# A change to a kernel

A Trainium2 kernel in raw Bass. Each change is traced through the code before it is run; then its result is given, and at the end why.

## The inputs

From the reference program:

~~~python
kernel_name = 'mk_metaformer_d2_conv_nhwc256_r2_0e1d6f'
~~~

The reference program's inputs, by name, type and shape:

~~~text
x: float32 [4, 32, 32, 128]
L0_conv_v_w: float32 [128, 256]
L0_conv_v_b: float32 [256]
L0_conv_qd_w: float32 [128, 144]
L0_conv_qd_b: float32 [144]
L0_conv_qs_w: float32 [128, 72]
L0_conv_qw_w: float32 [128, 72]
L0_conv_qw_b: float32 [72]
L0_conv_out_w: float32 [256, 128]
L0_conv_out_b: float32 [128]
L0_conv_prior: float32 [1, 1, 1, 1, 9, 2]
L0_conv_dscale: float32 [1, 1, 1, 8, 1, 1]
L0_ffn_gate_w: float32 [128, 8]
L0_ffn_gate_b: float32 [8]
L0_ffn_w1: float32 [8, 128, 512]
L0_ffn_b1: float32 [8, 512]
L0_ffn_w2: float32 [8, 512, 128]
L0_ffn_b2: float32 [8, 128]
L1_conv_Wqkv: float32 [128, 384]
L1_conv_bqkv: float32 [384]
L1_conv_rpb: float32 [8, 13, 13]
L1_conv_Wproj: float32 [128, 128]
L1_conv_bproj: float32 [128]
L1_ffn_gate_w: float32 [128, 8]
L1_ffn_gate_b: float32 [8]
L1_ffn_w1: float32 [8, 128, 512]
L1_ffn_b1: float32 [8, 512]
L1_ffn_w2: float32 [8, 512, 128]
L1_ffn_b2: float32 [8, 128]
~~~

## The kernel

This version passes the check below. Parts that the changes do not touch are left out, as marked.

~~~python
from contextlib import ExitStack
import numpy as np
import concourse.bass as bass
from concourse import mybir
ALU = mybir.AluOpType
ACT = mybir.ActivationFunctionType
AX = mybir.AxisListType
F32 = mybir.dt.float32
I32 = mybir.dt.int32
U32 = mybir.dt.uint32
P = 128
B, H, W, D = 4, 32, 32, 128
TILE_ROWS = P // W
TB = H // TILE_ROWS
NT = B * TB
G, C, K = 8, 32, 9
# ... lines 17 to 23 left out
PATCHES = H * W + PADM
MAX_SCALE = 6.0
CORNER_AT = [0, 1, W, W + 1]
VW, OFFW = G * C, GK * 4
# ... lines 28 to 33 stand in the diff
NB = W // BLK
KW = BLK + WIN - 1
KK = KW * KW
HALO = WIN // 2
PH = H + 2 * HALO
RING = 1
# ... lines 40 to 46 stand in the diff
    def __init__(self, sem, names):
        self.sem, self.names, self.at = sem, names.split(), 0
    def begin(self, eng, begun=0):
        eng.sem_inc(self.sem, (2 + begun) * len(self.names))
    def step(self, name):
        assert self.names[self.at] == name, (self.names[self.at], name)
        self.at = (self.at + 1) % len(self.names)
        return self.sem, 1
    def done(self, name, turn):
        return self.sem, turn * len(self.names) + (2 * len(self.names) + self.names.index(name) + 1)
    def all(self, turn):
        return self.done(self.names[-1], turn)
class Landed:
    def __init__(self, sem, dmas=1, ahead=1):
        self.sem, self.dmas, self.ahead = sem, dmas, ahead
    def begin(self, eng, begun=0):
        eng.sem_inc(self.sem, 16 * self.dmas * (self.ahead + begun))
    def one(self):
        return self.sem, 16
    def through(self, turn):
# ... lines 67 to 73 stand in the diff
            return ctx.enter_context(nc.sbuf_tensor(name, shape, dt))
        def sem(name):
            return ctx.enter_context(nc.semaphore(name))
# ... lines 77 to 80 left out
        X = sb("X", [P, NT, D])
        ident = sb("ident", [P, P])
        tri = sb("tri", [P, P])
        ones = sb("ones", [P, P])
# ... lines 85 to 87 left out
        heads = sb("heads", [P, NH])
        dec = sb("dec", [P, E])
# ... lines 90 to 96 left out
        w1 = [sb(f"w1_{n}", [D, E, F]) for n in range(2)]
        w2 = [sb(f"w2_{n}", [P, E * FC, D]) for n in range(2)]
        b1 = [sb(f"b1_{n}", [P, E * FC]) for n in range(2)]
        b2 = [sb(f"b2_{n}", [E, D]) for n in range(2)]
        gw = [sb(f"gw_{n}", [D, E]) for n in range(2)]
        gb = [sb(f"gb_{n}", [P, E]) for n in range(2)]
        taken = [sb(f"taken_{n}", [P, E]) for n in range(2)]
# ... lines 104 to 107 left out
        bias = sb("bias", [P, 3, 3, KK])
# ... lines 109 to 119 left out
        summed_T = sb("summed_T", [P, 2, P])
        st_m, mv_m, sd_m, rs_m = sb("st_m", [P, 6]), sb("mv_m", [P, 2]), sb("sd_m", [P, 2]), sb("rs_m", [P, 1])
# ... lines 122 to 135 stand in the diff
        soft = sb("soft", [P, 4, NB])
        turns = sb("turns", [P, 1024])
# ... lines 138 to 144 stand in the diff
        arena = sb("arena", [P, 4 * D + VW + OFFW + 17 * GK])
        cut = [0]
# ... lines 147 to 160 left out
        zeros = got[:, 0, 0:PATCHES]
        Z = [bank("Z0"), bank("Z1")]
        Y = bank("Y")
        M = bank("M")
        N = [bank("N0"), bank("N1")]
        CV = bank("CV")
        held = bank("held")
        tents_at, weights_at = 0, (K - 1) * W
        RB = [CV, M]
# ... lines 170 to 174 left out
        const_in = sem("const_in")
# ... lines 176 to 179 left out
        values_out = Landed(sem("values_out"), CORNERS)
        v_out = Landed(sem("v_out"), TILE_ROWS)
        v_in = Landed(sem("v_in"), KW)
# ... lines 183 to 188 stand in the diff
        place_v = Steps(sem("place_v"), "xn offs e1 sig off pos clamp spot spotw int flt "
                        "above floor frac frac0 in0 in1 w0 w1 wy wq flc lin rank")
        place_s = Steps(sem("place_s"), "xT exp")
        place_t = Steps(sem("place_t"), "xT offs")
        dense_v = Steps(sem("dense_v"), "apart weigh last m0 m1 m2 m3 m4 m5 m6 m7 m8")
        dense_s = Steps(sem("dense_s"), "abs tent s0 s1 out")
# ... lines 195 to 197 left out
        first_s = Steps(sem("first_s"), " ".join(f"xT{t}" for t in ts))
        first_t = Steps(sem("first_t"), " ".join([f"xT{t}" for t in ts] + [f"vals{t}" for t in ts]))
        measured = sem("measured")
        gath_g = Steps(sem("gath_g"), "c0 c1")
        conv_v = Steps(sem("conv_v"), "hold " + " ".join(f"m{q} r{q}" for q in range(NQ)) + " add")
        conv_t = Steps(sem("conv_t"), "T proj")
# ... lines 204 to 212 stand in the diff
        qkv_s = Steps(sem("qkv_s"), "std xT")
        qkv_t = Steps(sem("qkv_t"), "xT qkv")
        att_v = Steps(sem("att_v"), "qbd s0 s1 max neg rsum norm o1 add")
        att_s = Steps(sem("att_s"), "exp p0 p1 o0")
        att_t = Steps(sem("att_t"), "s0 s1 p0 p1 o proj")
        passed = sem("passed")
        block = ctx.enter_context(nc.Block())
        def slots(eng, conv, route, experts, close, qkv, attend, values, places, dense):
            def slot(i, u1, u0, u0_before, ends, qk, att, e1, val=True, place=True, final=False):
                last = NT - 1
                placed = place if not isinstance(i, int) else 0 < i <= NT - PLEAD
                tents = not final
                def beside_second(e):
# ... lines 226 to 258 stand in the diff
                        if ends:
                            route("logits", 0, i - 1, u0_before)
                        if qk:
                            qkv("turn", i - 2)
                        if placed:
                            places("corners", i - 1 + PLEAD)
                        if val:
# ... lines 266 to 348 stand in the diff
                    for e in range(E):
                        beside_second(e)
                if ends:
                    experts(u0, 0, i - 1, beside_first)
# ... lines 353 to 361 left out
            for i in range(NT - PLEAD, NT):
                slot(i, i * 2 - 5, i * 2 - 4, i * 2 - 6, True, True, True, True, val=False, place=False,
                     final=i == NT - 1)
            last = NT - 1
# ... lines 366 to 385 stand in the diff
                    attend("queries", last - 2, last - 1, last)
                if e == 6:
                    attend("scores", last - 2)
                if e == 7:
                    attend("weights", last - 2)
            def beside_1(e):
# ... lines 392 to 394 left out
                if e == 1:
                    qkv("stats", last, u)
                    attend("values", last - 2)
                if e == 2:
# ... lines 399 to 427 stand in the diff
                    attend("queries", last, last, last)
                if e == 4:
# ... lines 430 to 466 stand in the diff
            experts(u + 3, 1, last - 1, beside_3)
            experts(u + 4, 1, last, beside_4)
            close(u + 4, 1, last)
        CONSTS = PLACE_CONSTS = 0
        @block.sync
        def _(sp):
# ... lines 473 to 491 left out
            PLACE_CONSTS = 16 * len(place_loads)
# ... lines 493 to 500 left out
            for t in range(LEAD):
                sp.wait_ge(*first_v.done(f"vals{t}", 0))
                n0, m0 = t // TB * G, (t % TB) * P
                for q, at in enumerate(CORNER_AT):
                    dst = pv[n0:n0 + G, m0 + PADM - at:m0 + PADM - at + P, q * C:(q + 1) * C]
                    sp.dma_start(dst.rearrange("g m c -> m g c"),
# ... lines 507 to 513 stand in the diff
                (bq[:, :], bqkv[0:2 * D].rearrange("(n p) -> p n", p=P)),
                (bv[:, :], bqkv[2 * D:3 * D].partition_broadcast(P)),
                (bias[:, :, :, :], c_mask),
# ... lines 517 to 527 left out
            CONSTS = 16 * len(loads)
# ... lines 529 to 629 left out
        def _(v):
# ... lines 631 to 660 left out
                    v.tensor_scalar(sg, sg, 1.0, None, ALU.add).then_inc(*s("e1"))
# ... lines 662 to 793 left out
            v.memset(ones[:, :], 1.0).then_inc(setup, 1)
            for n in range(2):
                v.memset(taken[n][:, :], 0.0).then_inc(setup, 1)
            measure(LEAD, NT, 2 * LEAD + 3)
            for part in PLACES:
# ... lines 799 to 804 stand in the diff
                v.tensor_scalar(wp[:, h, :], wp[:, 0, :], heads[:, h:h + 1], None, ALU.mult).then_inc(setup, 1)
            v.wait_ge(rpb_in, 16 * BLK * BLK)
            bt = bias[:, :, :, :].rearrange("p t j k -> p (t j) k")
            v.tensor_tensor(bt, bt, prob[:, 0:1, :].to_broadcast([P, 9, KK]), ALU.add).then_inc(setup, 1)
            v.wait_ge(setup, 7 + NH)
            def conv(part, t, placed=None):
# ... lines 811 to 829 left out
                if part == "project":
                    xt = X[:, bass.ds(t, 1), :].rearrange("p o d -> p (o d)")
                    v.wait_ge(*conv_t.done("proj", t))
                    v.tensor_tensor(xt, CV[:, 256:384], xt, ALU.add).then_inc(*s("add"))
# ... lines 834 to 840 stand in the diff
                    v.bn_stats(st_m[:, :], xt).then_inc(*s("stats"))
                    v.wait_ge(*d("stats", t))
# ... lines 843 to 852 left out
                if part == "logits":
                    v.wait_ge(*route_t[n].done("lg", t))
                    v.tensor_tensor(lg, RB[n][:, 128:136], gb[n][:, :], ALU.add).then_inc(*s("lg"))
# ... lines 856 to 858 left out
                    v.tensor_scalar(small[n][:, 1:2], small[n][:, 0:1], -1.0, None, ALU.mult).then_inc(*s("neg"))
                    v.scalar_tensor_tensor(out=eqd, in0=lg, scalar=small[n][:, 0:1], in1=dec[:, :],
                                           op0=ALU.is_equal, op1=ALU.mult).then_inc(*s("eqd"))
                    v.wait_ge(*d("eqd", t))
# ... lines 863 to 872 stand in the diff
                        .then_inc(*s("taken"))
# ... lines 874 to 907 stand in the diff
                v.tensor_tensor(clip, clip, finite, ALU.mult).then_inc(*s("fpart"))
                v.tensor_scalar(hi, acc[:, :], BIGGEST, None, ALU.is_gt).then_inc(*s("hi"))
                v.wait_ge(*d("hi", u))
                v.scalar_tensor_tensor(out=hi, in0=acc[:, :], scalar=-BIGGEST, in1=hi,
                                       op0=ALU.is_lt, op1=ALU.subtract).then_inc(*s("sign"))
                v.tensor_tensor(xt, xt, clip, ALU.add).then_inc(*s("x1"))
# ... lines 914 to 916 left out
            def qkv(part, t, u=None, before=None):
# ... lines 918 to 946 left out
            def attend(part, t, after=None, looked=None):
# ... lines 948 to 977 left out
                if part == "values":
                    v.wait_ge(*att_t.done("o", t))
                    v.tensor_copy(OT_of[:, :, 1, :], N[1][:, :].rearrange("p (g w) -> p g w", g=NH * BLK)).then_inc(*s("o1"))
                if part == "project":
                    xt = X[:, bass.ds(t, 1), :].rearrange("p o d -> p (o d)")
                    v.wait_ge(*att_t.done("proj", t))
                    v.tensor_tensor(xt, N[0][:, 0:D], xt, ALU.add).then_inc(*s("add"))
# ... lines 985 to 991 stand in the diff
                    a.wait_ge(*val_t.done("xT", t))
                    a.activation(xt_p, CV[:, 0:P], ACT.Copy).then_inc(*val_s.step("xT"))
            def places(part, t, before=None):
# ... lines 995 to 1001 left out
            def dense(part, t, ks=(), before=None):
                s = dense_s.step
                if part == "apart":
                    a.wait_ge(*dense_v.done("apart", t))
                    flat = tent[:, :, :, :].rearrange("p a k w -> p (a k w)")
                    a.activation(flat, flat, ACT.Abs).then_inc(*s("abs"))
                    a.wait_ge(*dense_s.done("abs", t))
                    a.activation(flat, flat, ACT.Relu, scale=-1.0, bias=1.0).then_inc(*s("tent"))
                if part == "copy":
                    for k in range(2):
                        a.wait_ge(*dense_t.done("k8", t))
                        a.wait_ge(*dense_t.done("look", t - 1))
                        a.activation(spread[:, 4 * k:4 * k + 4, :].rearrange("p c q -> p (c q)"), N[k][:, :],
                                     ACT.Copy).then_inc(*s(f"s{k}"))
                if part == "look":
                    a.wait_ge(*dense_t.done("look", t))
                    a.wait_ge(*conv_t.done("T", t - 1))
                    a.activation(summed[:, DG * C:VW], N[0][:, 0:C], ACT.Copy).then_inc(*s("out"))
# ... lines 1020 to 1023 left out
            for t in range(LEAD):
                a.wait_ge(*first_t.done(f"xT{t}", 0))
                a.activation(first_xt[:, t, :], ALL[t % len(ALL)][:, 384:512], ACT.Copy)\
                    .then_inc(*first_s.step(f"xT{t}"))
            for part in PLACES:
                places(part, 0)
            measure(LEAD, NT, 2 * LEAD + 3)
# ... lines 1031 to 1060 stand in the diff
                    a.wait_ge(*(exp_t.done(f"y{e - 2}", u) if e >= 2 else exp_t.done(f"y{e + 6}", u - 1)))
                    for c in range(FC):
                        ins = a.activation(hid[:, e % 2, c, :], Z[e % 2][:, c * P:(c + 1) * P], ACT.Relu,
                                           bias=b1[n][:, e * FC + c:e * FC + c + 1])
# ... lines 1065 to 1072 left out
            def qkv(part, t, u=None, before=None):
                s = qkv_s.step
                if part == "stats":
                    a.wait_ge(*qkv_v.done("eps", t))
                    a.activation(sd_q[:, 1:2], sd_q[:, 0:1], ACT.Sqrt).then_inc(*s("std"))
                if part == "turn":
                    a.wait_ge(*qkv_t.done("xT", t))
                    a.activation(xt_q[:, :], M[:, 0:P], ACT.Copy).then_inc(*s("xT"))
            def attend(part, t, after=None, looked=None):
                s = att_s.step
                if part == "scores":
                    a.wait_ge(*att_v.done("neg", t))
                    for j in range(NB):
                        ins = a.activation(prob[:, j, :], prob[:, j, :], ACT.Exp, bias=soft[:, 1, j:j + 1],
                                           accum_out=soft[:, 2, j:j + 1])
                    ins.then_inc(*s("exp"))
                if part == "turn":
                    for k in range(2):
                        a.wait_ge(*att_t.done(f"p{k}", t))
                        a.activation(PT[0:KK, 4 * k:4 * k + 4, :].rearrange("p j q -> p (j q)"), N[k][0:KK, :],
                                     ACT.Copy).then_inc(*s(f"p{k}"))
                if part == "values":
                    a.wait_ge(*att_t.done("o", t))
                    a.activation(OT_of[:, :, 0, :], N[0][:, :].rearrange("p (g w) -> p g w", g=NH * BLK), ACT.Copy)\
                        .then_inc(*s("o0"))
            slots(a, conv, route, experts, close, qkv, attend, values, places, dense)
        @block.tensor
        def _(pe):
            for s in (first_t, place_t, dense_t, conv_t, *route_t, exp_t, qkv_t, att_t):
                s.begin(pe)
            def values(part, t, before=None):
                s = val_t.step
                if part == "turn":
# ... lines 1106 to 1112 stand in the diff
                    pe.matmul(CV[:, P:P + VW], xt_p, wv[:, :], start=True, stop=True).then_inc(*s("vals"))
            def places(part, t, before=None):
                s = place_t.step
                if part == "turn":
# ... lines 1117 to 1123 stand in the diff
                    pe.matmul(CV[:, 0:OFFW], xt_o, wo[:, :], start=True, stop=True).then_inc(*s("offs"))
            def dense(part, t, ks=(), before=None):
                s = dense_t.step
                if part == "sum":
                    for k in ks:
                        pe.wait_ge(*dense_v.done(f"m{k}", t))
                        if k == 0:
                            pe.wait_ge(*dense_s.done("out", t - 1))
                            if before is not None:
                                pe.wait_ge(*att_v.done("add", before))
                        for c in range(TB):
                            ins = pe.matmul(N[c // 4][:, (c % 4) * P:(c % 4 + 1) * P],
                                            made[:, k % MADE, c * P:(c + 1) * P], ident[:, :],
                                            start=(k == 0 and c % 4 == 0), stop=(k == K - 1 and c % 4 == 3))
                        ins.then_inc(*s(f"k{k}"))
                if part == "look":
                    pe.wait_ge(*dense_s.done("s1", t))
                    for c in range(TB):
                        ins = pe.matmul(N[0][:, 0:C], spread[:, c, :],
                                        v_dense[:, bass.ds(t // TB * TB + c, 1), :].rearrange("p o c -> p (o c)"),
                                        start=(c == 0), stop=(c == TB - 1))
                    ins.then_inc(*s("look"))
# ... lines 1146 to 1152 left out
            for t in range(LEAD):
# ... lines 1154 to 1156 left out
                pe.matmul(ALL[t % len(ALL)][:, 0:VW], first_xt[:, t, :], wv[:, :], start=True, stop=True)\
                    .then_inc(*first_t.step(f"vals{t}"))
            pe.wait_ge(place_in, PLACE_CONSTS)
            pe.wait_ge(*first_v.all(0))
# ... lines 1161 to 1173 stand in the diff
                    ins.then_inc(*s("T"))
                if part == "project":
                    pe.wait_ge(*conv_s.done("T", t))
                    pe.matmul(CV[:, 256:384], ones[0:1, :], rows[:, 0, :], start=True, stop=False)
                    pe.matmul(CV[:, 256:384], summed_T[:, 0, :], ow[:, 0, :], start=False, stop=False)
                    pe.matmul(CV[:, 256:384], summed_T[:, 1, :], ow[:, 1, :], start=False, stop=True)\
                        .then_inc(*s("proj"))
            def route(part, n, t, freed=None, after=None):
                s = route_t[n].step
# ... lines 1183 to 1225 stand in the diff
                    if e + 1 < E:
                        up(e + 1)
# ... lines 1228 to 1230 left out
                pass
            def qkv(part, t, u=None, before=None):
# ... lines 1233 to 1239 stand in the diff
                    for n in range(2):
                        pe.matmul(M[:, (n + 1) * P:(n + 2) * P], wqkv[:, n * D:(n + 1) * D], xt_q[:, :],
                                  start=True, stop=True)
                    pe.matmul(M[:, 384:512], xt_q[:, :], wqkv[:, 2 * D:3 * D], start=True, stop=True)\
                        .then_inc(*s("qkv"))
            def attend(part, t, after=None, looked=None):
                s = att_t.step
                if part == "queries":
# ... lines 1248 to 1252 left out
                    for j in range(NB):
                        ins = pe.matmul(N[j // 4][:, (j % 4) * P:(j % 4) * P + KK],
# ... lines 1255 to 1273 left out
                if part == "project":
# ... lines 1275 to 1277 left out
                    for h in range(NH):
                        ins = pe.matmul(N[0][:, 0:D], OT[:, h, :], wp[:, h, :], start=False, stop=(h == NH - 1))
                    ins.then_inc(*s("proj"))
            slots(pe, conv, route, experts, close, qkv, attend, values, places, dense)
def constants():
# ... lines 1283 to 1292 left out
    for at, blocks in ((q // BLK, (0, 1, TB - 1)), (q % BLK, (0, 1, NB - 1))):
        first = np.array([4 * k for k in blocks])
        key = first[None, :, None] - HALO + a[None, None, :]
# ... lines 1296 to 1302 stand in the diff
        "c_dec": np.broadcast_to(np.arange(E, 0, -1).astype(f), (P, E)).copy(),
        "c_mask": np.where(mask, f(0), f(-1e30)).astype(f).reshape(P, 3, 3, KK),
    }
CONV = ["v_w", "v_b", "qd_w", "qd_b", "qs_w", "qw_w", "qw_b", "out_w", "out_b", "prior", "dscale"]
MOE = ["gate_w", "gate_b", "w1", "b1", "w2", "b2"]
ATT = ["Wqkv", "bqkv", "rpb", "Wproj", "bproj"]
def program(nc, aps, out):
# ... lines 1310 to 1316 stand in the diff
    nc = bacc.Bacc("TRN2", target_bir_lowering=False, num_devices=1)
    arrays, aps = {}, {}
    for name, a in {**{k: np.asarray(v) for k, v in inputs.items()}, **constants()}.items():
        a = np.ascontiguousarray(a)
        arrays[f"in_{name}"] = a
        aps[name] = nc.dram_tensor(f"in_{name}", a.shape, mybir.dt.from_np(a.dtype), kind="ExternalInput").ap()
# ... lines 1323 to 1326 left out
~~~

## The check

Each version is built for the chip and then run in the instruction-level simulator with its race detector on. The run must end, and the outputs must be finite and agree with the reference within bounds. A version can fail by a data race, a semaphore race, a deadlock, NaN or inf, wrong values, a read of memory that it has not written, or a refusal by the build. The simulator fills memory that was never written with NaN and refuses most reads of bytes that still belong to an earlier tile. The race detector takes semaphore waits and drains, with what follows from them, as order. Queue order serves between TensorE's matmuls and transposes, except in the row-tile case below; on another engine it does not order a compute instruction's write after an earlier compute instruction's read, whatever the distance. It also counts as data races, when nothing orders them, two engines on one PSUM bank and 32-partition quadrant, reads included; two matmuls from different row tiles of one tiling mode into one bank and quadrant; and two Pool instructions in which different Q7 cores both read or both write the same 16 partitions, the cores being counted from each operand's start partition. A wait on an engine's compute instruction covers its earlier compute instructions. Most reads of SBUF or PSUM bytes last written under another tensor's name are refused, padding included.

## Change 1, to the kernel above

~~~diff
--- before.py
+++ after.py
@@ -28,6 +28,8 @@
 E, F = 8, 512
 FC = F // P
 CAPACITY = -(-5 * B * H * W // (4 * E))
+SPARE = 96
+OFF_LIMITS = -1e30
 BIGGEST = float(np.finfo(np.float32).max)
 NH, HD, WIN = 8, 16, 7
 BLK = 4
@@ -40,7 +42,7 @@
 QRING = 4
 LEAD = TB + 1
 PLEAD = 2
-SRING = 4
+SRING = 2
 MADE = 3
 PLACES = ("norm", "turn", "offsets", "places", "corners")
 class Steps:
@@ -67,7 +69,7 @@
         return self.sem, turn * (16 * self.dmas) + (1 + self.ahead) * 16 * self.dmas
 def build(nc, x, v_w, v_b, qd_w, qd_b, qs_w, qw_w, qw_b, out_w, out_b, prior, dscale,
           moe_weights, Wqkv, bqkv, rpb, Wproj, bproj,
-          c_ident, c_tri, c_iota, c_pos, c_base, c_heads, c_dec, c_mask, out):
+          c_ident, c_tri, c_iota, c_pos, c_base, c_heads, c_dec, c_mask, c_shift, out):
     ctx = ExitStack()
     with ctx:
         def sb(name, shape, dt=F32):
@@ -122,14 +124,15 @@
         st_q, mv_q, sd_q, rs_q = sb("st_q", [P, 6]), sb("mv_q", [P, 2]), sb("sd_q", [P, 2]), sb("rs_q", [P, 1])
         xn_q, xt_q = sb("xn_q", [P, D]), sb("xt_q", [D, P])
         xn_m = [sb(f"xn_m{n}", [P, D]) for n in range(2)]
-        xt_m = [sb(f"xt_m{n}", [D, P]) for n in range(2)]
+        xt_m = [sb(f"xt_m{n}", [D, E, P]) for n in range(2)]
         route_b = [sb(f"route{n}", [P, 7, E]) for n in range(2)]
         small = [sb(f"small{n}", [P, 6]) for n in range(2)]
-        gate_T = [sb(f"gate_T{n}", [E, P]) for n in range(2)]
-        share = [sb(f"share{n}", [P, D]) for n in range(2)]
+        hot_T = [sb(f"hot_T{n}", [E, P]) for n in range(2)]
+        cold_T = [sb(f"cold_T{n}", [E, P]) for n in range(2)]
         hid = sb("hid", [P, 2, FC, P])
         acc = sb("acc", [P, D])
         fin = sb("fin", [P, 3, D])
+        shift = fin[:, :, :].rearrange("p k d -> p (k d)")
         QT = sb("QT", [P, QRING, NB, BLK * BLK])
         KT = sb("KT", [P, RING * PH, PH])
         vt = sb("vt", [P, D])
@@ -138,7 +141,7 @@
         qbd = turns[:, :].rearrange("p (j h q) -> p j h q", j=NB, h=NH)
         spread = turns[:, :].rearrange("p (c q) -> p c q", c=TB)
         PT = sb("PT", [P, NB, P])[:, :, :]
-        OT = sb("OT", [P, NH, P])[:, :, :]
+        OT = PT
         OT_of = OT.rearrange("p h (a k w) -> p (h a) k w", a=BLK, k=2)
         vwin = sb("vwin", [P, NB, D])[:, :, :]
         prob = sb("prob", [P, NB, KK])[:, :, :]
@@ -183,6 +186,8 @@
         y_out = Landed(sem("y_out"))
         got_q = [Landed(sem(f"got_{q}"), QJ, ahead=0) for q in range(NQ)]
         setup = sem("setup")
+        shifted_t, shifted_s = sem("shifted_t"), sem("shifted_s")
+        masked = [Landed(sem(f"masked{n}")) for n in range(2)]
         val_v = Steps(sem("val_v"), "xn vals dense")
         val_s = Steps(sem("val_s"), "xT")
         val_t = Steps(sem("val_t"), "xT vals")
@@ -204,9 +209,9 @@
         conv_s = Steps(sem("conv_s"), "T")
         route_v = [Steps(sem(f"route{n}_v"), "stats aggr eps rstd xn lg max neg eqd first hot rsum pos taken "
                          "kept gate") for n in range(2)]
-        route_s = [Steps(sem(f"route{n}_s"), "std xT exp gT b2") for n in range(2)]
-        route_t = [Steps(sem(f"route{n}_t"), "xT lg cum gT b2") for n in range(2)]
-        exp_v = Steps(sem("exp_v"), "a0 a1 a2 a3 a4 a5 a6 a7 fin clip fpart hi sign x1 x2")
+        route_s = [Steps(sem(f"route{n}_s"), "std xT exp hot cold") for n in range(2)]
+        route_t = [Steps(sem(f"route{n}_t"), "xT lg cum") for n in range(2)]
+        exp_v = Steps(sem("exp_v"), "sum fin clip fpart hi sign x1 x2")
         exp_s = Steps(sem("exp_s"), "h0 h1 h2 h3 h4 h5 h6 h7")
         exp_t = Steps(sem("exp_t"), "z0 z1 y0 z2 y1 z3 y2 z4 y3 z5 y4 z6 y5 z7 y6 y7")
         qkv_v = Steps(sem("qkv_v"), "stats aggr eps rstd xn q k v")
@@ -226,33 +231,30 @@
                     if e == 0:
                         if qk:
                             close(u0_before, 0, i - 2)
-                        if e1:
-                            route("gate", 1, i - 4)
                         if ends:
                             conv("turn", i - 1, i - 1 + PLEAD if placed else last)
+                        dense("make", i, range(5, 6))
+                        dense("sum", i, range(4, 5))
                     if e == 1:
                         if ends:
                             conv("project", i - 1)
                             route("stats", 0, i - 1)
-                        if e1:
-                            route("gate_T", 1, i - 4)
-                        dense("make", i, range(0, 2))
+                        dense("make", i, range(6, 8))
+                        dense("sum", i, range(5, 6))
                     if e == 2:
                         if qk:
                             qkv("stats", i - 2, u0_before)
                         if ends:
                             route("norm", 0, i - 1)
-                        if e1:
-                            route("share", 1, i - 4)
-                        dense("sum", i, range(0, 2), i - 4 if att else None)
-                        dense("make", i, range(2, 4))
+                        dense("make", i, range(8, 9))
+                        dense("sum", i, range(6, 8))
                     if e == 3:
                         if ends:
                             route("turn", 0, i - 1, u0_before)
                         if qk:
                             qkv("norm", i - 2)
-                        dense("sum", i, range(2, 4))
-                        dense("make", i, range(4, 5))
+                        dense("sum", i, range(8, 9))
+                        dense("copy", i)
                         if placed:
                             places("places", i - 1 + PLEAD)
                     if e == 4:
@@ -266,83 +268,95 @@
                             values("norm", i + LEAD)
                         if place:
                             places("norm", i + PLEAD)
-                        dense("sum", i, range(4, 5))
-                        dense("make", i, range(5, 7))
+                        dense("look", i)
                     if e == 5:
                         if ends:
                             route("gate", 0, i - 1)
                         if qk:
                             qkv("project", i - 2)
-                        dense("sum", i, range(5, 7))
-                        dense("make", i, range(7, 9))
+                        conv(0, i)
                     if e == 6:
                         if ends:
-                            route("gate_T", 0, i - 1)
-                        conv(0, i)
-                        dense("sum", i, range(7, 9))
-                        dense("copy", i)
+                            route("count", 0, i - 1)
+                        if att:
+                            attend("queries", i - 3, i - 2, i)
+                        conv(1, i)
                     if e == 7:
-                        if ends:
-                            route("share", 0, i - 1)
-                        conv(1, i)
-                        dense("look", i)
+                        if att:
+                            attend("scores", i - 3)
                 def beside_first(e):
                     if e == 0:
                         if e1:
                             close(u1, 1, i - 4)
                         if att:
-                            attend("queries", i - 3, i - 2, i)
+                            attend("weights", i - 3)
                         if val:
                             values("turn", i + LEAD, i - 1 if ends else None)
                         conv(2, i)
                     if e == 1:
                         if att:
-                            attend("scores", i - 3)
+                            attend("turn", i - 3)
                         if val:
                             values("values", i + LEAD)
                         conv(3, i)
                     if e == 2:
                         if att:
-                            attend("weights", i - 3)
+                            attend("values", i - 3)
                         if place:
                             places("turn", i + PLEAD, (i + LEAD if val else last, i - 1))
                         conv(4, i)
+                        if tents:
+                            dense("apart", i + 1)
                     if e == 3:
                         if att:
-                            attend("turn", i - 3)
+                            attend("project", i - 3)
+                            route("stats", 1, i - 3)
                         if place:
                             places("offsets", i + PLEAD)
-                        conv(5, i)
+                        if tents:
+                            dense("weigh", i + 1)
+                            dense("make", i + 1, range(0, 1))
+                        if final:
+                            conv(5, i)
                     if e == 4:
                         if att:
-                            attend("values", i - 3)
+                            route("norm", 1, i - 3)
+                            route("turn", 1, i - 3, u1, i - 2)
+                        if not final:
+                            conv(5, i)
+                        if tents:
+                            dense("sum", i + 1, range(0, 1), i - 3 if att else None)
                         if final:
                             conv(6, i)
                     if e == 5:
                         if att:
-                            attend("project", i - 3)
-                            route("stats", 1, i - 3)
+                            route("logits", 1, i - 3, u1)
+                        if tents:
+                            dense("make", i + 1, range(1, 3))
                         if final:
                             conv("turn", i, last)
                     if e == 6:
                         if att:
-                            route("norm", 1, i - 3)
-                            route("turn", 1, i - 3, u1, i - 2)
+                            route("gate", 1, i - 3)
+                        if not final:
+                            conv(6, i)
                         if tents:
-                            dense("apart", i + 1)
+                            dense("make", i + 1, range(3, 4))
+                            dense("sum", i + 1, range(1, 3))
                         if final:
                             conv("project", i)
                             route("stats", 0, i)
                     if e == 7:
                         if att:
-                            route("logits", 1, i - 3, u1)
-                        if not final:
-                            conv(6, i)
+                            route("count", 1, i - 3)
                         if tents:
-                            dense("weigh", i + 1)
+                            dense("make", i + 1, range(4, 5))
+                            dense("sum", i + 1, range(3, 4))
                         if final:
                             route("norm", 0, i)
                             route("turn", 0, i, u0)
+                            route("logits", 0, i, u0)
+                            route("gate", 0, i)
                 if e1:
                     experts(u1, 1, i - 4, beside_second)
                 else:
@@ -366,20 +380,14 @@
             u = 2 * NT - 5
             def beside_0(e):
                 if e == 0:
+                    route("count", 0, last)
                     close(u - 1, 0, last - 1)
-                    route("gate", 1, last - 3)
-                    route("logits", 0, last, u - 1)
                 if e == 1:
                     qkv("stats", last - 1, u - 1)
-                    route("gate_T", 1, last - 3)
-                    route("gate", 0, last)
                 if e == 2:
                     qkv("norm", last - 1)
-                    route("share", 1, last - 3)
-                    route("gate_T", 0, last)
                 if e == 3:
                     qkv("turn", last - 1)
-                    route("share", 0, last)
                 if e == 4:
                     qkv("project", last - 1)
                 if e == 5:
@@ -399,29 +407,28 @@
                     qkv("norm", last)
                     attend("project", last - 2)
                 if e == 3:
+                    qkv("turn", last, None, last - 3)
                     route("stats", 1, last - 2)
-                    qkv("turn", last, None, last - 3)
                 if e == 4:
+                    qkv("project", last)
                     route("norm", 1, last - 2)
-                    qkv("project", last)
                 if e == 5:
+                    route("turn", 1, last - 2, u + 1, last)
                     attend("queries", last - 1, last, last)
                 if e == 6:
-                    route("turn", 1, last - 2, u + 1, last)
+                    route("logits", 1, last - 2, u + 1)
                     attend("scores", last - 1)
                 if e == 7:
-                    route("logits", 1, last - 2, u + 1)
+                    route("gate", 1, last - 2)
                     attend("weights", last - 1)
             def beside_2(e):
                 if e == 0:
                     close(u + 1, 1, last - 3)
-                    route("gate", 1, last - 2)
+                    route("count", 1, last - 2)
                     attend("turn", last - 1)
                 if e == 1:
-                    route("gate_T", 1, last - 2)
                     attend("values", last - 1)
                 if e == 2:
-                    route("share", 1, last - 2)
                     attend("project", last - 1)
                 if e == 3:
                     route("stats", 1, last - 1)
@@ -430,37 +437,33 @@
                     route("norm", 1, last - 1)
                     attend("scores", last)
                 if e == 5:
+                    route("turn", 1, last - 1, u + 2, last)
                     attend("weights", last)
                 if e == 6:
-                    route("turn", 1, last - 1, u + 2, last)
+                    route("logits", 1, last - 1, u + 2)
                     attend("turn", last)
                 if e == 7:
-                    route("logits", 1, last - 1, u + 2)
+                    route("gate", 1, last - 1)
                     attend("values", last)
             def beside_3(e):
                 if e == 0:
                     close(u + 2, 1, last - 2)
-                    route("gate", 1, last - 1)
+                    route("count", 1, last - 1)
                     attend("project", last)
                 if e == 1:
-                    route("gate_T", 1, last - 1)
+                    route("stats", 1, last)
                 if e == 2:
-                    route("share", 1, last - 1)
-                    route("stats", 1, last)
-                if e == 3:
                     route("norm", 1, last)
+                if e == 5:
+                    route("turn", 1, last, u + 3, last)
                 if e == 6:
-                    route("turn", 1, last, u + 3, last)
+                    route("logits", 1, last, u + 3)
                 if e == 7:
-                    route("logits", 1, last, u + 3)
+                    route("gate", 1, last)
             def beside_4(e):
                 if e == 0:
                     close(u + 3, 1, last - 1)
-                    route("gate", 1, last)
-                if e == 1:
-                    route("gate_T", 1, last)
-                if e == 2:
-                    route("share", 1, last)
+                    route("count", 1, last)
             experts(u, 0, last, beside_0)
             experts(u + 1, 1, last - 3, beside_1)
             experts(u + 2, 1, last - 2, beside_2)
@@ -507,7 +510,7 @@
                                  first_vs[:, t, :].rearrange("p (g c) -> p g c", g=G)).then_inc(first_out, 16)
             sp.dma_start(X[:, LEAD:NT, :], xv[:, LEAD:NT, :]).then_inc(x_in[1], 16)
             loads = [
-                (heads[:, :], c_heads), (dec[:, :], c_dec), (tri[:, :], c_tri),
+                (heads[:, :], c_heads), (dec[:, :], c_dec), (shift[:, 0:P + 1], c_shift), (tri[:, :], c_tri),
                 (ow[:, :, :], out_w.rearrange("(n p) d -> p n d", p=P)),
                 (rows[:, 0, :], out_b.unsqueeze(0)), (rows[:, 1, :], bproj.unsqueeze(0)),
                 (wqkv[:, :], Wqkv), (wp[:, 0, :], Wproj),
@@ -799,6 +802,7 @@
                 places(part, 1)
             dense("apart", 0)
             dense("weigh", 0)
+            dense("make", 0, range(0, 5))
             v.wait_ge(const_in, CONSTS)
             for h in range(NH - 1, -1, -1):
                 v.wait_ge(setup, 6 + (NH - 1 - h))
@@ -834,7 +838,7 @@
             def route(part, n, t, freed=None, after=None):
                 d, s = route_v[n].done, route_v[n].step
                 xt = X[:, bass.ds(t, 1), :].rearrange("p o d -> p (o d)")
-                lg, eqd, hot, ps, kept, gate = (route_b[n][:, k, :] for k in range(6))
+                lg, eqd, hot, ps, kept = (route_b[n][:, k, :] for k in range(5))
                 if part == "stats":
                     v.wait_ge(*(conv_v, att_v)[n].all(t))
                     v.sem_inc(passed, 1)
@@ -863,10 +867,10 @@
                     v.tensor_reduce(small[n][:, 2:3], eqd, AX.X, ALU.max).then_inc(*s("first"))
                     v.wait_ge(*d("first", t))
                     v.tensor_scalar(hot, eqd, small[n][:, 2:3], None, ALU.is_equal).then_inc(*s("hot"))
-                if part == "gate":
+                if part == "count":
                     v.wait_ge(*route_s[n].done("exp", t))
                     v.reciprocal(small[n][:, 4:5], small[n][:, 3:4]).then_inc(*s("rsum"))
-                    v.wait_ge(*route_t[n].done("cum", t))
+                    v.wait_ge(*route_s[n].done("cold", t))
                     v.tensor_tensor(ps, RB[n][:, 136:144], taken[n][:, :], ALU.add).then_inc(*s("pos"))
                     v.wait_ge(*d("pos", t))
                     v.tensor_tensor(taken[n][:, :], RB[n][:, 144:152], taken[n][:, :], ALU.add)\
@@ -874,34 +878,20 @@
                     v.scalar_tensor_tensor(out=kept, in0=ps, scalar=float(CAPACITY), in1=hot,
                                            op0=ALU.is_le, op1=ALU.mult).then_inc(*s("kept"))
                     v.wait_ge(*d("kept", t))
-                    v.tensor_scalar(gate, kept, small[n][:, 4:5], None, ALU.mult).then_inc(*s("gate"))
-            def add_up(u, n, t, e0, e1):
-                d, s = exp_v.done, exp_v.step
-                gate = route_b[n][:, 5, :]
-                v.wait_ge(*exp_t.done(f"y{e1 - 1}", u))
-                for e in range(e0, e1):
-                    so_far = acc
-                    if e == 0:
-                        v.wait_ge(*route_v[n].done("gate", t))
-                        v.wait_ge(*route_s[n].done("b2", t))
-                        v.wait_ge(*exp_v.all(u - 1))
-                        so_far = share[n]
-                    else:
-                        v.wait_ge(*d(f"a{e - 1}", u))
-                    v.scalar_tensor_tensor(out=acc[:, :], in0=Y[:, (e % 4) * D:(e % 4 + 1) * D],
-                                           scalar=gate[:, e:e + 1], in1=so_far[:, :],
-                                           op0=ALU.mult, op1=ALU.add).then_inc(*s(f"a{e}"))
+                    v.tensor_reduce(small[n][:, 5:6], kept, AX.X, ALU.max).then_inc(*s("gate"))
             def experts(u, n, t, beside):
                 for e in range(E):
-                    if e == 4:
-                        add_up(u, n, t, 0, 4)
                     beside(e)
             def close(u, n, t):
                 d, s = exp_v.done, exp_v.step
                 xt = X[:, bass.ds(t, 1), :].rearrange("p o d -> p (o d)")
-                add_up(u, n, t, 4, E)
+                v.wait_ge(*exp_t.done(f"y{E - 1}", u))
+                v.wait_ge(*route_v[n].done("gate", t))
+                v.wait_ge(*exp_v.all(u - 1))
+                v.tensor_scalar(acc[:, :], Y[:, 0:D], small[n][:, 5:6], small[n][:, 4:5], ALU.mult, ALU.mult)\
+                    .then_inc(*s("sum"))
                 finite, clip, hi = (fin[:, k, :] for k in range(3))
-                v.wait_ge(*d(f"a{E - 1}", u))
+                v.wait_ge(*d("sum", u))
                 v.tensor_scalar(finite, acc[:, :], 0.0, 0.0, ALU.mult, ALU.is_equal).then_inc(*s("fin"))
                 v.tensor_scalar(clip, acc[:, :], -BIGGEST, BIGGEST, ALU.max, ALU.min).then_inc(*s("clip"))
                 v.wait_ge(*d("clip", u))
@@ -985,7 +975,7 @@
             slots(v, conv, route, experts, close, qkv, attend, values, places, dense)
         @block.scalar
         def _(a):
-            for s in (first_s, place_s, dense_s, conv_s, *route_s, exp_s, qkv_s, att_s):
+            for s in (first_s, place_s, dense_s, conv_s, *route_s, exp_s, qkv_s, att_s, *masked):
                 s.begin(a)
             def values(part, t, before=None):
                 if part == "turn":
@@ -1031,30 +1021,38 @@
             for part in PLACES:
                 places(part, 1)
             dense("apart", 0)
+            a.wait_ge(const_in, CONSTS)
+            for k in range(2 * E):
+                a.wait_ge(shifted_t, k + 1)
+                a.activation(w1[k // E][:, k % E, :], Z[k % 2][:, :], ACT.Identity, bias=shift[:, P:P + 1])\
+                    .then_inc(shifted_s, 1)
             def conv(part, t, placed=None):
                 if part == "turn":
                     a.wait_ge(*conv_t.done("T", t))
                     a.activation(summed_T[:, :, :].rearrange("p n q -> p (n q)"), CV[:, 0:256], ACT.Copy)\
                         .then_inc(*conv_s.step("T"))
             def route(part, n, t, freed=None, after=None):
-                s = route_s[n].step
+                s, s_done = route_s[n].step, route_s[n].done
                 if part == "stats":
                     a.wait_ge(*route_v[n].done("eps", t))
                     a.activation(sd_m[:, 1:2], sd_m[:, 0:1], ACT.Sqrt).then_inc(*s("std"))
                 if part == "turn":
                     a.wait_ge(*route_t[n].done("xT", t))
                     a.wait_ge(*exp_t.done("z7", freed))
-                    a.activation(xt_m[n][:, :], RB[n][:, 0:P], ACT.Copy).then_inc(*s("xT"))
+                    a.activation(xt_m[n][:, :, :], RB[n][:, 0:P].unsqueeze(1).to_broadcast([P, E, P]), ACT.Copy)\
+                        .then_inc(*s("xT"))
                 if part == "logits":
                     a.wait_ge(*route_v[n].done("neg", t))
                     a.activation(route_b[n][:, 6, :], route_b[n][:, 0, :], ACT.Exp, bias=small[n][:, 1:2],
                                  accum_out=small[n][:, 3:4]).then_inc(*s("exp"))
-                if part == "gate_T":
-                    a.wait_ge(*route_t[n].done("gT", t))
-                    a.activation(gate_T[n][:, :], RB[n][0:E, 152:280], ACT.Copy).then_inc(*s("gT"))
-                if part == "share":
-                    a.wait_ge(*route_t[n].done("b2", t))
-                    a.activation(share[n][:, :], RB[n][:, 280:408], ACT.Copy).then_inc(*s("b2"))
+                if part == "gate":
+                    a.wait_ge(*route_t[n].done("cum", t))
+                    a.activation(hot_T[n][:, :], RB[n][0:E, 152:280], ACT.Copy).then_inc(*s("hot"))
+                    a.wait_ge(*masked[n].through(t - 1))
+                    a.activation(cold_T[n][:, :], RB[n][0:E, 152:280], ACT.Relu, scale=-1.0, bias=1.0)\
+                        .then_inc(*s("cold"))
+                    a.wait_ge(*s_done("cold", t))
+                    a.dma_start(xt_m[n][SPARE:SPARE + 1, :, :], cold_T[n][:, :]).then_inc(*masked[n].one())
             def experts(u, n, t, beside):
                 def relu(e):
                     a.wait_ge(*exp_t.done(f"z{e}", u))
@@ -1106,7 +1104,8 @@
                     pe.wait_ge(*val_v.done("xn", t))
                     pe.wait_ge(*val_v.done("dense", t - 1))
                     if before is not None:
-                        pe.wait_ge(*route_s[0].done("b2", before))
+                        pe.wait_ge(*route_s[0].done("cold", before))
+                        pe.wait_ge(*route_v[0].done("taken", before))
                     pe.transpose(CV[:, 0:P], xn_p, ident[:, :]).then_inc(*s("xT"))
                 if part == "values":
                     pe.wait_ge(*val_s.done("xT", t))
@@ -1117,7 +1116,8 @@
                     pe.wait_ge(*place_v.done("xn", t))
                     pe.wait_ge(*val_v.done("dense", before[0]))
                     pe.wait_ge(*place_v.done("offs", t - 1))
-                    pe.wait_ge(*route_s[0].done("b2", before[1]))
+                    pe.wait_ge(*route_s[0].done("cold", before[1]))
+                    pe.wait_ge(*route_v[0].done("taken", before[1]))
                     pe.transpose(CV[:, 384:512], xn_o, ident[:, :]).then_inc(*s("xT"))
                 if part == "offsets":
                     pe.wait_ge(*place_s.done("xT", t))
@@ -1161,13 +1161,22 @@
             for t in range(PLEAD):
                 for part in PLACES:
                     places(part, t, (LEAD - 1, -1))
+            dense("sum", 0, range(0, 4))
+            pe.wait_ge(const_in, CONSTS)
+            for k in range(2 * E):
+                if k >= 2:
+                    pe.wait_ge(shifted_s, k - 1)
+                pe.matmul(Z[k % 2][:, :], shift[:, 0:P], w1[k // E][:, k % E, :], start=True, stop=True)\
+                    .then_inc(shifted_t, 1)
+            pe.wait_ge(shifted_s, 2 * E)
             pe.wait_ge(setup, 7 + NH)
             def conv(part, t, placed=None):
                 s = conv_t.step
                 if part == "turn":
                     pe.wait_ge(*conv_v.done(f"r{NQ - 1}", t))
                     pe.wait_ge(*dense_s.done("out", t))
-                    pe.wait_ge(*route_s[0].done("b2", t - 1))
+                    pe.wait_ge(*route_s[0].done("cold", t - 1))
+                    pe.wait_ge(*route_v[0].done("taken", t - 1))
                     pe.wait_ge(*place_v.done("offs", placed))
                     for n in range(2):
                         ins = pe.transpose(CV[:, n * P:(n + 1) * P], summed[:, n * P:(n + 1) * P], ident[:, :])
@@ -1183,43 +1192,38 @@
                 if part == "turn":
                     pe.wait_ge(*route_v[n].done("xn", t))
                     if n == 1:
-                        pe.wait_ge(*route_s[n].done("b2", t - 1))
+                        pe.wait_ge(*route_s[n].done("cold", t - 1))
+                        pe.wait_ge(*route_v[n].done("taken", t - 1))
                         pe.wait_ge(*qkv_v.done("v", after))
                     pe.transpose(RB[n][:, 0:P], xn_m[n][:, :], ident[:, :]).then_inc(*s("xT"))
                 if part == "logits":
                     pe.wait_ge(*route_s[n].done("xT", t))
-                    pe.matmul(RB[n][:, 128:136], xt_m[n][:, :], gw[n][:, :], start=True, stop=True)\
+                    pe.matmul(RB[n][:, 128:136], xt_m[n][:, 0, :], gw[n][:, :], start=True, stop=True)\
                         .then_inc(*s("lg"))
                 if part == "gate":
                     pe.wait_ge(*route_v[n].done("hot", t))
                     hot = route_b[n][:, 2, :]
                     pe.matmul(RB[n][:, 136:144], tri[:, :], hot, start=True, stop=True)
-                    pe.matmul(RB[n][:, 144:152], ones[:, :], hot, start=True, stop=True).then_inc(*s("cum"))
-                if part == "gate_T":
-                    pe.wait_ge(*route_v[n].done("gate", t))
-                    pe.matmul(RB[n][0:E, 152:280], route_b[n][:, 5, :], ident[:, :], start=True, stop=True)\
-                        .then_inc(*s("gT"))
-                if part == "share":
-                    pe.wait_ge(*route_s[n].done("gT", t))
-                    pe.matmul(RB[n][:, 280:408], gate_T[n][:, :], b2[n][:, :], start=True, stop=True)\
-                        .then_inc(*s("b2"))
+                    pe.matmul(RB[n][:, 144:152], ones[:, :], hot, start=True, stop=True)
+                    pe.matmul(RB[n][0:E, 152:280], hot, ident[:, :], start=True, stop=True).then_inc(*s("cum"))
             def experts(u, n, t, beside):
                 s = exp_t.step
                 def up(e):
                     pe.wait_ge(*(exp_s.done(f"h{e - 2}", u) if e >= 2 else exp_s.done(f"h{e + 6}", u - 1)))
                     if e == 0:
-                        pe.wait_ge(*route_s[n].done("xT", t))
+                        pe.wait_ge(*masked[n].through(t))
                     for c in range(FC):
                         ins = pe.matmul(Z[e % 2][:, c * P:(c + 1) * P], w1[n][:, e, c * P:(c + 1) * P],
-                                        xt_m[n][:, :], start=True, stop=True)
+                                        xt_m[n][:, e, :], start=True, stop=True)
                     ins.then_inc(*s(f"z{e}"))
                 def down(e):
                     pe.wait_ge(*exp_s.done(f"h{e}", u))
-                    if e % 4 == 0:
-                        pe.wait_ge(*(exp_v.done("a3", u) if e == 4 else exp_v.done("a7", u - 1)))
+                    if e == 0:
+                        pe.wait_ge(*exp_v.done("sum", u - 1))
+                        pe.matmul(Y[:, 0:D], hot_T[n][:, :], b2[n][:, :], start=True, stop=False)
                     for c in range(FC):
-                        ins = pe.matmul(Y[:, (e % 4) * D:(e % 4 + 1) * D], hid[:, e % 2, c, :],
-                                        w2[n][:, e * FC + c, :], start=(c == 0), stop=(c == FC - 1))
+                        ins = pe.matmul(Y[:, 0:D], hid[:, e % 2, c, :], w2[n][:, e * FC + c, :],
+                                        start=False, stop=(e == E - 1 and c == FC - 1))
                     ins.then_inc(*s(f"y{e}"))
                 up(0)
                 for e in range(E):
@@ -1233,7 +1237,8 @@
                 s = qkv_t.step
                 if part == "turn":
                     pe.wait_ge(*qkv_v.done("xn", t))
-                    pe.wait_ge(*route_s[1].done("b2", t - 2 if before is None else before))
+                    pe.wait_ge(*route_s[1].done("cold", t - 2 if before is None else before))
+                    pe.wait_ge(*route_v[1].done("taken", t - 2 if before is None else before))
                     pe.transpose(M[:, 0:P], xn_q[:, :], ident[:, :]).then_inc(*s("xT"))
                 if part == "project":
                     pe.wait_ge(*qkv_s.done("xT", t))
@@ -1296,7 +1301,13 @@
         start = np.clip(first[None, :] + at[:, None] - HALO, 0, H - WIN)
         ok.append((key >= start[:, :, None]) & (key < start[:, :, None] + WIN))
     mask = ok[0][:, :, None, :, None] & ok[1][:, None, :, None, :]
+    shift = np.zeros((P, P + 1), f)
+    shift[:, 0:P] = np.eye(P, dtype=f)
+    shift[SPARE, 0:P] = -1.0
+    shift[:, SPARE] = 0.0
+    shift[SPARE, P] = OFF_LIMITS
     return {
+        "c_shift": shift,
         "c_ident": np.eye(P, dtype=f), "c_tri": np.triu(np.ones((P, P), f)), "c_pos": pos, "c_base": base,
         "c_iota": np.broadcast_to(np.arange(W), (P, W)).astype(f),
         "c_heads": (p[:, None] // HD == np.arange(NH)[None, :]).astype(f),
@@ -1310,7 +1321,7 @@
     build(nc, aps["x"], *[aps[f"L0_conv_{n}"] for n in CONV],
           [[aps[f"L{k}_ffn_{n}"] for n in MOE] for k in range(2)],
           *[aps[f"L1_conv_{n}"] for n in ATT],
-          *[aps[n] for n in ("c_ident", "c_tri", "c_iota", "c_pos", "c_base", "c_heads", "c_dec", "c_mask")], out)
+          *[aps[n] for n in ("c_ident", "c_tri", "c_iota", "c_pos", "c_base", "c_heads", "c_dec", "c_mask", "c_shift")], out)
 def kernel(**inputs):
     import concourse.bacc as bacc
     from concourse.bass_utils import run_bass_kernel_spmd
~~~

### Trace

**1. Hunks in order.**
- Constants: `SPARE = 96`, `OFF_LIMITS`, `SRING` 4 to 2. `build` takes `c_shift`.
- SBUF: `xt_m` becomes `[D, E, P]`; `hot_T` and `cold_T` replace `gate_T`; `share` goes; `shift` is a view of `fin`; `OT = PT`.
- Semaphores: `shifted_t`, `shifted_s`, `masked`. `route_s`, `route_t` and `exp_v` get new step lists.
- `slot`: dense, conv, attend and route parts move; `count` replaces the old V half of `gate`.
- Tail: `beside_0` to `beside_4` are reordered.
- Load of `shift`; V prologue `make` 0..4; V `count` writes `small[n][:, 5:6]`; `add_up` goes and `close` scales `Y[:, 0:D]` once.
- ACT: w1 shift copies, broadcast `xt_m`, `hot_T`/`cold_T`, DMA into row 96.
- PE: prologue sums and shift matmuls, new CV and M waits, b2 folded into Y.
- Host: the `c_shift` array.

**2. The arithmetic.** `shift` gives out[m] = w1[m] - w1[96] for m other than 96, and 0 at 96; ACT's bias then makes row 96 -1e30. Normalised rows sum to zero up to rounding, so dropping x[96] is compensated. A token outside expert e has cold = 1 and Relu gives 0; inside, cold = 0 and the row adds 0. Y starts from `hot_T` times `b2`, and `close` multiplies by kept and 1/rsum. The formula holds.

**3. Prologue shift.** PE k waits `shifted_s` >= k-1 for k >= 2: k=2 needs one ACT copy, k=15 needs 14, exactly the copy out of the same Z bank. ACT k waits `shifted_t` >= k+1, so it overwrites w1 only after PE read it. PE ends with `pe.wait_ge(shifted_s, 2 * E)`. Can V's `fin` writes destroy `shift` early? `close` waits `y7`, which PE issues after that wait. Closed. Both readers wait `const_in`; which loads carry w1 is in left-out lines.

**4. Row 96.** Logits read block 0 of `xt_m`, row 96 included. The DMA follows ACT's wait on `cum`, which covers PE's `lg`, and the wait on `cold`, which covers ACT's own `xT`. `masked` starts at 16; t=0 brings 32, and `through(0)` is 32; `through(-1)` is 16. ACT waits `through(t - 1)` before rewriting `cold_T`, so one DMA at a time is in flight and its full 16 is awaited, as the Trainium skill requires in its DMA page. `up(0)` waits `through(t)`, and the next `xT` write waits `z7` of the previous user. `hot_T` is rewritten after `cum(t+1)`, which PE issues after the `down(0)` that read it, in the last slot too (`e == 7`). Source `[E, P]` and destination `[1, E, P]` hold 1024 elements each; how the builder treats the differing ranks is not printed.

**5. Dense order.** V prologue makes m0..m4; with `MADE` 3, m3 needs k0 and m4 needs k1, and PE sums k0..k3 before the loop. In a slot: m5/k4, m6 m7/k5, m8/k6 k7, k8 and copy, look. Then k0 of i+1 comes at first-half `e == 4`, after attend `project` at `e == 3`, with a wait on `att_v` `add`. No cycle appears. `queries` at second-half `e == 6` comes after `look` at `e == 4` and after qkv `project` at `e == 5`. `SRING`'s buffer and its guards are left out; the printed schedule has places i+2 written after make and conv of tile i, so two tiles suffice for those readers.

**6. OT over PT.** ACT and V write OT after `att_t` `o`, so after PE's PT reads. The next PT write waits `p0` of t+1, which PE issues after `project` t. OT is fully written by the two halves. Closed. Space: `xt_m` +7168 B, `OT` -4096 B, the route buffers cancel, `SRING` shrinks something; the total cannot be formed.

**7. CV, M and Y.** V's `pos` waits ACT's `cold`, so ACT and V do not read the bank together. PE's next writers wait both `cold` and `taken`. In Y only one group is open: start on b2, then seven middle experts and a stop at the eighth; `down(0)` waits `sum` of u-1, and `close` waits `y7`. Closed.

**8. `small` between `count` and `close`.** The scale of a tile now lives in `small[n][:, 4:5]` and `[:, 5:6]`, one copy per n. Does `close` of t always come before `count` of t+1 on V?
- Middle slot, n=0: `close(u0_before, 0, i - 2)` at second-half `e == 0`, `count` 0, i-1 at `e == 6`. Right order.
- n=1: `close(u1, 1, i - 4)` at first-half `e == 0`, `count` 1, i-3 at `e == 7`. Right.
- `beside_2`, `beside_3` and `beside_4`: `close` is printed before `count`. Right.
- `beside_0`: `route("count", 0, last)` and then `close(u - 1, 0, last - 1)`. Reversed.

**9. Following `beside_0`.** With NT=32, last=31 and u=59. The final slot ran `experts(58, 0, 30, ...)`, so `close(58, 0, 30)` belongs to tile 30. Before it V runs `count` for tile 31, whose `v.reciprocal` overwrites column 4 and whose last instruction is `v.tensor_reduce(small[n][:, 5:6], kept, AX.X, ALU.max)`. `close` then reads both columns as scalars. Tile 30 is scaled with tile 31's flags and probabilities: wrong values on any schedule.

**10. Are that write and that read ordered?** Between them V waits on three things:
- `exp_t.done("y7", 58)`. PE's path to y7 of 58 needs no V `count` of 31.
- `route_v[0].done("gate", 30)`. This is tile 30's increment, reached a slot earlier; the fresh write is `gate` of 31.
- `exp_v.all(57)`, an earlier close.

None covers the tensor_reduce issued just before `tensor_scalar(acc, Y, small[5:6], small[4:5], ...)`. Column 4 is covered through `d("kept", t)`, but column 5 is written after that wait. The Trainium skill's VectorE page says the DRAIN does not make a same-engine read-after-write safe, and names exactly a `[P,1]` `tensor_reduce` result used as the next op's scalar as stale without a semaphore. So this is an unordered write and read of `small0` column 5.

**11. Weighing.** The wrong scale for tile 30 and the unordered pair on `small0` come from the same swapped lines, and both are certain. The race detector meets the pair during the run, before outputs are compared. Should it let a same-engine read after write pass, the values of tile 30 would be compared and differ. The unseen `SRING` guards and the DMA ranks rank below. The forecast is a data race, with wrong values as the alternative.

Verdict before the run: it fails with a data race (chance of passing: 5 in 100).

### Result

The version failed with a data race.

~~~text
RaceCondition: Single-core race (core 0)
READ(small0) without proper synchronization with prior op WRITE(small0) which is DVE instruction #3842, but this READ is only synchronized with DVE instructions through #3841.
Prior Instruction I-4490 : DVE TensorReduce wait:S[route0_v]>=543 out=[dt.float32@small0_set+5:[[6, 128], [1, 1]]] in=[dt.float32@route0_set+32:[[56, 128], [1, 8]]] op=AluOpType.max axis=AxisListType.X  update:S[route0_v]++1
Current Instruction I-4494 : DVE TensorScalarPtr wait:S[exp_v]>=480 out=[dt.float32@acc_set:[[128, 128], [1, 128]]] in=[dt.float32@Y_set:[[512, 128], [1, 128]], dt.float32@small0_set+5:[[6, 128], [1, 1]], dt.float32@small0_set+4:[[6, 128], [1, 1]]] op0=AluOpType.mult reverse0=False op1=AluOpType.mult reverse1=False apply_transpose=False is_tensor_scalar_addr=False is_scalar_tensor_tensor=False is_tensor_tensor_scan=False negate_second_output=False  update:S[exp_v]++1
~~~

## Trying a fix

Steps 8 to 10 found this: `small0_set+5` is written by `I-4490`, the `gate` reduction of tile 31 after `route0_v` 543, and read by `I-4494`, `close` of tile 30 after `exp_v` 480. A repair must put `close` before `count` in `beside_0`, the only reversed pair.

~~~diff
--- before.py
+++ after.py
@@ -381,6 +381,6 @@
             def beside_0(e):
                 if e == 0:
+                    close(u - 1, 0, last - 1)
                     route("count", 0, last)
-                    close(u - 1, 0, last - 1)
                 if e == 1:
                     qkv("stats", last - 1, u - 1)
~~~

`close` now reads tile 30's two scalars, and its later wait on `sum` orders that read before `count` of tile 31 writes them. Its wait on `y7` needs nothing from that `count`, so no cycle arises there. No count or space changes. The main risk is a fault later in the tail that the race hid, such as ACT's earlier `turn` waiting `z7`, since its order against `relu` stands in left-out lines. A pass is expected. Chance of passing: 88 in 100.

The patched version passed the check.

The pass confirms that the swap removes the reported pair and that no later fault in the tail stops the check, the `turn` wait on `z7` included; that doubt rested on left-out lines. The patch cures the fault, keeps the whole change and adds no wait. It gives up only the place of `count` ahead of `close` in `beside_0`. No other printed place needs mending, and the patched version was not run on a chip. The swap is not the only possible repair, as the word "must" in the try has it: a second copy of the two columns, chosen by tile, would also keep tile 30's scale (not run).

## Why change 1 failed

The deciding rule is that VectorE queue order does not make a read after a write safe; the check's rules and the Trainium skill's VectorE page agree. Before the change `close` stood ahead of both `gate` calls in `beside_0`, and the scale was not a pair of columns read by `close` alone: `add_up` took it from `route_b`.

A chip is harmed as well: column 4, which the wait on `kept` covers, already holds tile 31's value when `close` of tile 30 reads it. Column 5 may hold either tile's flag, since that page reports a `[P,1]` `tensor_reduce` result read stale as the next op's scalar operand. A wait there alone would leave tile 30 with tile 31's values (not run).

The trace in hindsight. The forecast was right. Steps 8 to 10 decided it, and they hold: step 8 found the reversed pair, step 9 placed it at tiles 30 and 31, and step 10 named the column that the message reports.

The wrong scale of step 9 has the same cause and is absent from the patched version; its size in the output was not run. The pass of the patched version settles, for this check, the doubts on the `SRING` guards, which rested on left-out lines, on the DMA of differing ranks into row 96, and on the space total that could not be formed.

To carry over. When a change moves a per-tile result into a buffer with one copy per stream, check in every hand-written tail block that the consumer of tile t is issued before the producer of tile t+1, and that a completion wait or a drain separates any VectorE write from a VectorE read of the same bytes.
